# A change to a kernel

A Trainium2 kernel in raw Bass. Each change is traced through the code before it is run; then its result is given, and at the end why.

## The inputs

From the reference program:

~~~python
kernel_name = 'mk_conv_seq_d2_conv_nchw128_r4_8f1e76'
~~~

The reference program's inputs, by name, type and shape:

~~~text
x: float32 [8, 32, 32, 32]
L0_conv_ln1_g: float32 [32]
L0_conv_ln1_b: float32 [32]
L0_conv_scale: float32 [1]
L0_conv_q1: float32 [32, 32, 1, 1]
L0_conv_q3: float32 [32, 32, 3, 3]
L0_conv_k1: float32 [32, 32, 1, 1]
L0_conv_k3: float32 [32, 32, 3, 3]
L0_conv_v1: float32 [32, 32, 1, 1]
L0_conv_v3: float32 [32, 32, 3, 3]
L0_conv_o_w: float32 [32, 32, 1, 1]
L0_conv_ln2_g: float32 [32]
L0_conv_ln2_b: float32 [32]
L0_conv_g1: float32 [64, 32, 1, 1]
L0_conv_g3: float32 [64, 64, 3, 3]
L0_conv_i1: float32 [64, 32, 1, 1]
L0_conv_i3: float32 [64, 64, 3, 3]
L0_conv_r1: float32 [32, 64, 1, 1]
L1_conv_conv1_w: float32 [32, 32, 3, 3]
L1_conv_conv1_b: float32 [32]
L1_conv_conv2_w: float32 [32, 32, 3, 3]
L1_conv_conv2_b: float32 [32]
L1_conv_mask_w: float32 [32, 32, 3, 3]
L1_conv_mask_b: float32 [32]
L1_conv_q_w: float32 [32, 32, 1, 1]
L1_conv_q_b: float32 [32]
L1_conv_k_w: float32 [32, 32, 1, 1]
L1_conv_k_b: float32 [32]
L1_conv_v_w: float32 [32, 32, 1, 1]
L1_conv_v_b: float32 [32]
~~~

## The kernel

This version passes the check below. Parts that the changes do not touch are left out, as marked.

~~~python
from contextlib import ExitStack
import concourse.bass as bass
from concourse import mybir
F32 = mybir.dt.float32
BF16 = mybir.dt.bfloat16
ALU = mybir.AluOpType
ACT = mybir.ActivationFunctionType
AX = mybir.AxisListType
P = 128
B, C, H, W = 8, 32, 32, 32
PAIRS = B // 2
R = P // C
RH = H // R
BLK = RH * W
PW = W + 2
PLANE = (H + 2) * W
D = 4
EC = 64
EPS = 1e-5
# ... lines 20 to 22 left out
KH, KW = TH + 2, TW + 2
KEYS = KH * KW
TA, TB = RH // TH, W // TW
# ... lines 26 to 32 stand in the diff
V_END = V_OW + D * C
WD = W // D
SLOTS = D + 3
I_MEAN, I_SHIFT, I_MOMENT, I_WAIT, I_BLOCK_VAR, I_VAR, I_RSTD = range(7)
# ... lines 37 to 39 left out
        self.sem, self.counts, self.start = sem, counts, start
    def at(self, pair, k):
        assert k or self.start, self.sem
        return sum(self.counts[:pair]) + k + self.start
    def before(self, pair):
        return self.at(pair, 0)
    def done(self, pair):
        return self.at(pair, self.counts[pair])
def build(nc, x, shape_consts, vectors, w1_qkv, w3_qkv, w1_gi, w3_gi, conv_w, l1_qkv, r1_t, out):
    with ExitStack() as ctx:
        def sb(name, shape, dt=F32):
            return ctx.enter_context(nc.sbuf_tensor(name, shape, dt))
        def sem(name):
            return ctx.enter_context(nc.semaphore(name))
        signals = []
        def signal(name, per_pair, start=0):
            signals.append(Signal(sem(name), per_pair, start))
            return signals[-1]
        ps = ctx.enter_context(nc.psum_tensor("ps", [P, 8, BANK], F32))
        kc = sb("kc", [P, K_END])
        vec = sb("vec", [P, V_END])
        w1a = sb("w1a", [C, 3 * C])
# ... lines 62 to 68 stand in the diff
        w_bd = sb("w_bd", [P, 3, P])
        w_r1 = sb("w_r1", [P, 2, C])
        ident_bf = sb("ident_bf", [P, P], BF16)
# ... lines 72 to 75 left out
        neg_half = sb("neg_half", [P, 2 * RH])
        x_norm = sb("x_norm", [P, 2, BLK])
        x_res = sb("x_res", [P, 2, BLK])
        x1 = sb("x1", [P, 2, BLK])
        x2 = sb("x2", [P, 2, BLK])
        out_s = sb("out_s", [P, 2, BLK])
        ln1_out = sb("ln1_out", [P, SLOTS, 2, RH * WD])
# ... lines 83 to 93 stand in the diff
        v4 = sb("v4", [P, 2, BLK])
        sc_m = sb("sc_m", [P, 2 * D, C])
        sc_d = sb("sc_d", [P, 2 * D])
        sm = sb("sm", [P, 4, 2 * D])
        mix_p = sb("mix_p", [P, 2, D, C])
# ... lines 99 to 106 left out
        inorm_v = sb("inorm_v", [P, 7, 2])
# ... lines 108 to 117 left out
        p_t = sb("p_t", [P, UNITS // 2 * R, 2, TH * TW])
        out1 = sb("out1", [P, 2 * BLK])
        res = sb("res", [P, 2 * BLK])
        pv = sb("pv", [P, 2 * BLK])
        dif = sb("dif", [P, 2 * BLK])
# ... lines 123 to 135 stand in the diff
        copies[2] = {"dve": [(3, r) for r in range(R)], "act": [(2, r) for r in range(R)],
# ... lines 137 to 147 stand in the diff
        g_qkt_sb = signal("qkt_in_sbuf", 2)
        g_v4 = signal("v4_in_psum", 1, start=1)
        g_v4_sb = signal("v4_in_sbuf", 1)
# ... lines 151 to 155 left out
        g_x1 = signal("x1_done", 1)
        g_i = signal("gate_info_in_psum", 4, start=1)
# ... lines 158 to 194 left out
        x_dram, out_dram = [t.rearrange("n p m -> p n m") for t in (x, out)]
        def is_first(pair):
            return pair == 0
# ... lines 198 to 207 left out
        def plane(t):
            return t[:, :, :].rearrange("p i (y x) -> p i y x", x=W)
        def shift_copies(copy, src, planes, s, row_blocks):
            cut_left, cut_right = max(1 - s, 0), max(s - 1, 0)
            n = W - cut_left - cut_right
            for r in row_blocks:
                ins = copy(plane(planes)[C * s:C * s + C, :, 1 + RH * r:1 + RH * r + RH, cut_left:cut_left + n],
# ... lines 215 to 225 stand in the diff
            return ins
        def slots_free(engine, pair):
            if pair > 1:
                engine.wait_ge(g_v4.sem, g_v4.done(pair - 2))
        Z_LN1 = 4
        Z_PADS = Z_LN1 + 7
        W_QKV, W_ALL = 3, 8
        @block.sync
        def _(sp):
# ... lines 235 to 246 stand in the diff
                sp.dma_start(w_r1[EC * h:EC * h + EC, h, :], r1_t).then_inc(s_diag, 16)
            for g in signals:
                if g.start:
                    sp.sem_inc(g.sem, g.start)
            def ln1_planes(pair):
                slots_free(sp, pair)
                sp.wait_ge(g_ln[0].sem, g_ln[0].done(pair))
                for s, r in copies[pair]["dma"]:
                    sp.dma_start(slot_planes(pair, s, r), slots_of(s, r)).then_inc(planes_by["ln1"]["dma"].sem, 16)
            def halo(pair):
                sp.wait_ge(g_xm.sem, g_xm.done(pair))
                sp.dma_start(xm[C:P, :, 0, :], xm[0:P - C, :, RH, :]).then_inc(g_halo.sem, 16)
                sp.dma_start(xm[0:P - C, :, RH + 1, :], xm[C:P, :, 1, :]).then_inc(g_halo.sem, 16)
            def store(pair):
# ... lines 261 to 268 stand in the diff
                    sp.wait_ge(g_x1.sem, g_x1.done(pair - 1))
                load(x_res, g_x, pair)
            def step(pair, norm):
# ... lines 272 to 274 left out
                halo(pair)
                if norm:
                    ln1_planes(pair + 3)
# ... lines 278 to 284 stand in the diff
            load_res(1)
            ln1_planes(2)
            step(0, True)
            step(PAIRS - 3, False)
            but_last, last = PAIRS - 2, PAIRS - 1
# ... lines 290 to 293 left out
            sp.wait_ge(g_out.sem, g_out.done(last))
        @block.gpsimd
        def _(pool):
            nc.gpsimd.memset(neg_half[:, :], -0.5).then_inc(s_zero, 1)
# ... lines 298 to 303 stand in the diff
                nc.gpsimd.tensor_tensor(ln_s[n][:, 3, :], ln_s[n][:, 2, :], neg_half[:, :], ALU.pow)\
                  .then_inc(rs.sem, 1)
            def inorm_rstd(pair):
                pool.wait_ge(g_in.sem, g_in.at(pair, 7))
                nc.gpsimd.tensor_tensor(inorm_v[:, I_RSTD, :], inorm_v[:, I_VAR, :], neg_half[:, 0:2], ALU.pow)\
                  .then_inc(g_inr.sem, 1)
            def scaled_weights(pair):
# ... lines 311 to 317 stand in the diff
            def residual(pair):
                g = g_res
                pool.wait_ge(g_xm.sem, g_xm.at(pair, 1))
                pool.wait_ge(g_fin.sem, g_fin.before(pair))
                nc.gpsimd.tensor_tensor(omm[:, :], ones[:, :], msk[:, :], ALU.subtract).then_inc(g.sem, 1)
                pool.wait_ge(g_o1.sem, g_o1.done(pair))
                pool.wait_ge(g_x2.sem, g_x2.done(pair))
                nc.gpsimd.tensor_tensor(res[:, :], out1[:, :], flat(x2[:, :, :]), ALU.add).then_inc(g.sem, 1)
                pool.wait_ge(g.sem, g.at(pair, 1))
                nc.gpsimd.tensor_tensor(dif[:, :], omm[:, :], out1[:, :], ALU.mult).then_inc(g.sem, 1)
                pool.wait_ge(g.sem, g.at(pair, 3))
                nc.gpsimd.tensor_tensor(res[:, :], res[:, :], dif[:, :], ALU.subtract).then_inc(g.sem, 1)
            def final(pair):
                g = g_fin
                pool.wait_ge(g_pv_sb.sem, g_pv_sb.done(pair))
                nc.gpsimd.tensor_tensor(dif[:, :], pv[:, :], omm[:, :], ALU.mult).then_inc(g.sem, 1)
                pool.wait_ge(g.sem, g.at(pair, 1))
                pool.wait_ge(g_out.sem, g_out.before(pair))
                nc.gpsimd.tensor_tensor(flat(out_s[:, :, :]), dif[:, :], res[:, :], ALU.add).then_inc(g.sem, 1)
            def step(pair, norm):
                residual(pair)
                if norm:
                    rstd(0, pair + 3)
                rstd(1, pair + 2)
                inorm_rstd(pair + 1)
                scaled_weights(pair + 1)
                final(pair)
            def clear_rows(t, width):
# ... lines 346 to 353 stand in the diff
            clear_edges(sh_x2)
            clear_edges(sh_in)
            clear(xm)
# ... lines 357 to 363 stand in the diff
            rstd(0, 2)
            pool.wait_ge(s_diag, 16 * (1 + R + 2))
            rstd(1, 1)
# ... lines 367 to 369 left out
            step(PAIRS - 3, False)
            but_last, last = PAIRS - 2, PAIRS - 1
            residual(but_last)
            inorm_rstd(last)
            scaled_weights(last)
            final(but_last)
# ... lines 376 to 388 stand in the diff
                act.wait_ge(src_ready.sem, src_ready.done(pair))
                if name == "ln1":
                    slots_free(act, pair)
                    slot_copies(act_copy, pair, "act").then_inc(planes_by[name]["act"].sem, 1)
                else:
                    act.wait_ge(reader.sem, reader.before(pair))
                    shift_copies(act_copy, src, dst, 1, (R - 1,))
                    shift_copies(act_copy, src, dst, 2, range(R)).then_inc(planes_by[name]["act"].sem, 1)
            def qk_t_evac(pair, i):
                act.wait_ge(g_qkt.sem, g_qkt.at(pair, i + 1))
                act.wait_ge(g_gram.sem, g_gram.before(pair))
                nc.scalar.activation(qk_t[:, i, :], ps[:, i, :], ACT.Copy).then_inc(g_qkt_sb.sem, 1)
            def v4_evac(pair):
                act.wait_ge(g_v4.sem, g_v4.done(pair))
                act.wait_ge(g_y.sem, g_y.before(pair))
                nc.scalar.activation(v4[:, :, :].rearrange("p i m -> p (i m)"), ps[:, 2, :], ACT.Copy)\
                  .then_inc(g_v4_sb.sem, 1)
            def load_exp_table():
                nc.scalar.activation(table_in[:, :], vec[:, V_SCALE:V_SCALE + 1], ACT.Exp)
            def head_exp(pair):
                act.wait_ge(g_score.sem, g_score.at(pair, 5))
                nc.scalar.activation(sm[:, 2, :], sm[:, 1, :], ACT.Exp).then_inc(g_pexp.sem, 1)
            def gelu(pair, n):
                act.wait_ge(g_i.sem, g_i.at(pair, n + 1))
                act.wait_ge(g_gi.sem, g_gi.before(pair))
                nc.scalar.activation(gate[EC:P, n, :], ps[0:EC, GI_BANKS[n], :], ACT.Gelu).then_inc(g_gelu.sem, 1)
            def conv1_evac(pair, early=False):
                act.wait_ge(g_in.sem, g_in.at(pair, 1))
                act.wait_ge(g_act.sem, g_act.before(pair))
                nc.scalar.activation(hc[:, :, :].rearrange("p i m -> p (i m)"), ps[:, conv1_bank(early), :],
                                     ACT.Identity, bias=vec[:, V_BC1:V_BC1 + 1]).then_inc(g_c1_sb.sem, 1)
# ... lines 420 to 431 left out
            def q_evac(pair):
                act.wait_ge(g_q.sem, g_q.done(pair))
                act.wait_ge(g_s.sem, g_s.before(pair))
                for r in range(R // 2):
                    rows = slice(C * r, C * r + C)
# ... lines 437 to 445 left out
            def key_windows(pair):
                act.wait_ge(g_halo.sem, g_halo.done(pair))
                act.wait_ge(g_v.sem, g_v.before(pair))
                for ia in range(2 * TA):
                    i, a = ia // TA, ia % TA
                    for b in range(TB):
                        ins = nc.scalar.activation(
# ... lines 453 to 460 left out
            def probs_t(pair):
                act.wait_ge(g_pv.sem, g_pv.before(pair))
                for t in range(2):
                    act.wait_ge(g_t.sem, g_t.at(pair, t + 1))
                    for h in range(2):
                        rows = slice(KSLOT * h, KSLOT * h + KSLOT)
# ... lines 467 to 474 left out
            def ln1_planes(pair):
                planes("ln1", ln1_out, sh_ln1, g_ln[0], g_v4, pair)
# ... lines 477 to 482 left out
            def step(pair, norm):
# ... lines 484 to 502 left out
                if norm:
                    ln1_planes(pair + 3)
                gelu(pair + 1, 2)
                gelu(pair + 1, 3)
                probs_t(pair)
                x2_planes(pair + 1)
# ... lines 509 to 539 stand in the diff
            load_exp_table()
            squares(1, last)
            conv1_evac(but_last)
# ... lines 543 to 562 left out
            key_windows(last)
            window_exp(last)
            out1_evac(last, True)
# ... lines 566 to 577 stand in the diff
                for d in range(2):
                    nc.vector.tensor_copy(w_qk[:, :, d, :, :].rearrange("p y m o -> p m y o"), qk_f[:, d])\
                      .then_inc(s_wready, 1)
                nc.vector.tensor_copy(w_v[:, :, :], ps[:, 2, 0:3 * C].rearrange("p (y o) -> p y o", o=C))\
# ... lines 582 to 588 stand in the diff
                  .then_inc(s_wready, 1)
                dve.wait_ge(s_consts, 16)
                nc.vector.tensor_copy(ident_bf[:, :], kc[:, K_ID:K_ID + P]).then_inc(s_wready, 1)
                nc.vector.tensor_copy(win_bf[:, :], kc[:, K_WIN:K_END]).then_inc(s_wready, 1)
                dve.wait_ge(s_wready, W_ALL)
            def clear(*buffers):
                for t in buffers:
                    nc.vector.memset(t[:], 0.0).then_inc(s_late, 1)
            def ln_per_row(n, k):
# ... lines 598 to 603 stand in the diff
                nc.vector.reduce_sum(ln_s[n][:, 0, :], x3, AX.X).then_inc(g.sem, 1)
                dve.wait_ge(g.sem, g.at(pair, 1))
                nc.vector.scalar_tensor_tensor(out=ln_c[n][:, :, :], in0=ln_per_row(n, 0), scalar=1.0 / W, in1=x3,
                                               op0=ALU.mult, op1=ALU.subtract).then_inc(g.sem, 1)
                dve.wait_ge(g.sem, g.at(pair, 2))
                nc.vector.tensor_tensor(ln_d[n][:, :, :], ln_c[n][:, :, :], ln_per_col(2 * n), ALU.mult)\
                  .then_inc(g.sem, 1)
            def ln_var(n, pair):
                g, sq = g_ln[n], g_sq[n]
                dve.wait_ge(sq.sem, sq.done(pair))
                nc.vector.reduce_sum(ln_s[n][:, 1, :], ln_q[n][:, :, :], AX.X).then_inc(g.sem, 1)
                dve.wait_ge(g.sem, g.at(pair, 4))
                nc.vector.tensor_scalar(ln_s[n][:, 2, :], ln_s[n][:, 1, :], 1.0 / W, EPS, ALU.mult, ALU.add)\
                  .then_inc(g.sem, 1)
            def ln_apply(n, dst, name, pair):
                g, rs = g_ln[n], g_rs[n]
                dve.wait_ge(rs.sem, rs.done(pair))
# ... lines 621 to 624 left out
                by_col, centered = ln_per_col(2 * n + 1), ln_d[n][:, :, :]
                if n == 0:
                    to = dst[:, 1:1 + D, :, :].rearrange("p d i (y x) -> p d (i y) x", x=WD)
                    by_col, centered = [t.rearrange("p y (x d) -> p d y x", d=D) for t in (by_col, centered)]
                else:
                    to = dst[:, :, :].rearrange("p i (y x) -> p (i y) x", x=W)
                nc.vector.tensor_tensor(to, by_col, centered, ALU.subtract).then_inc(g.sem, 1)
            def ln1_neighbours(pair):
                g = g_ln[0]
                dve.wait_ge(g.sem, g.at(pair, 7))
                rows = ln1_out[:, :, :, :].rearrange("p d i (y x) -> p d (i y) x", x=WD)
                nc.vector.tensor_copy(rows[:, 0, :, 1:WD], rows[:, D, :, 0:WD - 1]).then_inc(g.sem, 1)
# ... lines 637 to 651 left out
            def ln1_center(pair):
                dve.wait_ge(g_xn.sem, g_xn.done(pair))
                ln_center(0, x_norm[:, :, :], pair)
            def ln1_apply(pair):
                ln_apply(0, ln1_out, "ln1", pair)
                ln1_neighbours(pair)
                planes("ln1", ln1_out, sh_ln1, g_ln[0], g_v4, pair)
# ... lines 659 to 708 left out
            def ln2_apply(pair):
                ln_apply(1, ln2_out, "ln2", pair)
                planes("ln2", ln2_out, sh_ln2, g_ln[1], g_i, pair)
# ... lines 712 to 816 left out
            def window_probs(pair):
                g = g_sm
                for h in range(2):
                    units = slice(UPB * h, UPB * h + UPB)
                    dve.wait_ge(g_we.sem, g_we.at(pair, h + 1))
                    nc.vector.reduce_sum(wsm[:, 1, units], prob[:, units, 0:KEYS], AX.X).then_inc(g.sem, 1)
# ... lines 823 to 828 left out
            def final(pair):
# ... lines 830 to 833 left out
                nc.vector.scalar_tensor_tensor(out=dif[:, :], in0=ps[:, 5, :], scalar=vec[:, V_BV:V_BV + 1],
                                               in1=omm[:, :], op0=ALU.add, op1=ALU.mult).then_inc(g.sem, 1)
                dve.wait_ge(g.sem, g.at(pair, 1))
                dve.wait_ge(g_out.sem, g_out.before(pair))
                nc.vector.tensor_tensor(flat(out_s[:, :, :]), dif[:, :], res[:, :], ALU.add).then_inc(g.sem, 1)
# ... lines 839 to 841 left out
            def step(pair, norm):
# ... lines 843 to 864 left out
                if norm:
                    ln1_apply(pair + 3)
                gated(pair + 1, 0)
                gated(pair + 1, 1)
# ... lines 869 to 900 stand in the diff
            x2_all(0)
            step(0, True)
            step(PAIRS - 3, False)
            but_last, last = PAIRS - 2, PAIRS - 1
# ... lines 905 to 933 left out
            window_softmax(last)
            window_probs(last)
            v_evac(last)
# ... lines 937 to 944 stand in the diff
                        at, q = 3 * C * (2 * d + m), C * (s + d)
                        nc.tensor.matmul(ps[q:q + C, 0, at:at + 3 * C], w1a[:, C * m:C * m + C],
                                         w3a[:, s, m, :], start=True, stop=True)
            for s in range(3):
# ... lines 949 to 957 stand in the diff
                for _ in range(n):
                    nc.tensor.matmul(ps[:, bank, at:BANK], busy[:, 0:P], busy[:, 0:BANK - at],
                                     start=True, stop=True)
            def block_conv(planes, bank, weight):
                for dy in range(3):
                    for r in range(R):
                        mm = nc.tensor.matmul(ps[C * r:C * r + C, bank, :], weight(dy),
                                              plane(planes)[:, :, RH * r + dy:RH * r + dy + RH, 0:W],
                                              start=(dy == 0), stop=(dy == 2))
                return mm
# ... lines 968 to 975 stand in the diff
                    for d in range(0, D, 2):
                        to = ps[:, i, 2 * P * h:2 * P * h + 2 * P]\
                            .rearrange("p (m d c) -> p d m c", m=2, d=D)[:, d:d + 2, :, :]
                        for dy in range(3):
                            y = H // 2 * h + dy
                            mm = nc.tensor.matmul(to, sh_ln1[pair % 2][:, d, i, WD * y:WD * y + P],
                                                  w_qk[:, dy, :, :, :].rearrange("p d m c -> p (d m c)"),
# ... lines 983 to 995 stand in the diff
                for i in range(2):
                    pe.wait_ge(g_qkt_sb.sem, g_qkt_sb.at(pair, i + 1))
                    t = qk_t[:, i, :].rearrange("p (h m k) -> p h m k", h=2, m=2)
                    for h in range(2):
                        mm = nc.tensor.matmul(ps[:, 3, P * i:P * i + P], t[:, h, 1, :], t[:, h, 0, :],
                                              start=(h == 0), stop=(h == 1))
                mm.then_inc(g_gram.sem, 1)
            def by_head(pair):
                pe.wait_ge(g_score.sem, g_score.at(pair, 2))
                nc.tensor.matmul(ps[:, 3, 2 * P:2 * P + 2 * D], kc[:, K_HEAD:K_HEAD + P], sc_d[:, :],
                                 start=True, stop=True).then_inc(g_rep.sem, 1)
            def attn_out(pair):
                pe.wait_ge(g_score.sem, g_score.done(pair))
                pe.wait_ge(g_v4_sb.sem, g_v4_sb.done(pair))
                for i in range(2):
                    mm = nc.tensor.matmul(ps[:, 3, BLK * i:BLK * i + BLK],
                                          mix[:, i, :, :].rearrange("p j o -> p (j o)"), v4[:, i, :],
                                          start=True, stop=True)
                mm.then_inc(g_y.sem, 1)
            def front_read(pair):
# ... lines 1016 to 1032 stand in the diff
                    mm = nc.tensor.matmul(ps[C * r:C * r + C, 1, :], w_r1[:, r // 2, :],
                                          gi[:, :, BLK * (r % 2):BLK * (r % 2) + BLK], start=True, stop=True)
                mm.then_inc(g_r1.sem, 1)
            def conv1(pair, early=False, busy_for=0):
# ... lines 1037 to 1040 left out
                block_conv(sh_x2, conv1_bank(early), lambda dy: w_conv[:, 0, dy, :]).then_inc(g_c1.sem, 1)
# ... lines 1042 to 1052 left out
            def refine_conv(k, bank):
                for i in range(2):
                    for dy in range(3):
                        for r in range(R):
                            mm = nc.tensor.matmul(ps[C * r:C * r + C, bank, BLK * i:BLK * i + BLK],
# ... lines 1058 to 1068 left out
            def window_q(pair):
                pe.wait_ge(g_xm.sem, g_xm.done(pair))
                for ia in range(2 * TA):
# ... lines 1072 to 1074 left out
                    mm = nc.tensor.matmul(ps[:, 4, P * ia:P * ia + P], w_bd[:, 0, :], rhs, start=True, stop=True)
                mm.then_inc(g_q.sem, 1)
            def window_k(pair, busy_for=0):
# ... lines 1078 to 1082 left out
                for i in range(2):
                    mm = nc.tensor.matmul(ps[:, 5 + i, 0:(RH + 2) * PW], w_bd[:, 1, :],
# ... lines 1085 to 1097 left out
            def window_scores(pair, busy_for=0):
# ... lines 1099 to 1101 left out
                for bank in range(2):
                    nc.tensor.matmul(ps[:, 5 + bank, 0:UPB * KEYS], ident_bf[:, :], win_bf[:, :],
                                     start=True, stop=False, skip_group_check=True)
                    for n in range(UPB):
                        u = UPB * bank + n
                        i, a, b = u // (TA * TB), u // TB % TA, u % TB
                        for r in range(0, R, 2):
                            mm = nc.tensor.matmul(ps[C * r:C * r + 2 * C, 5 + bank, KEYS * n:KEYS * n + KEYS],
# ... lines 1110 to 1112 left out
                    mm.then_inc(g_s.sem, 1)
            def probs_transposed(pair):
                for t in range(UNITS // 2):
# ... lines 1116 to 1118 left out
                    mm = nc.tensor.transpose(ps[:, (7, 4)[t // 4], P * (t % 4):P * (t % 4) + P],
                                             prob[:, 2 * t:2 * t + 2, :].rearrange("p u k -> p (u k)"),
                                             kc[:, K_ID:K_ID + P])
                    if t % 4 == 3:
                        mm.then_inc(g_t.sem, 1)
            def window_out(pair, busy_for=0):
                stay_busy(busy_for, 5)
                pe.wait_ge(g_t_sb.sem, g_t_sb.done(pair))
                for t in range(UNITS // 2):
                    i, a, b = t // (TA * TB // 2), t // (TB // 2) % TA, 2 * (t % (TB // 2))
                    for r in range(R):
                        o = ps[C * r:C * r + C, 5, :].rearrange("p (i a y b x) -> p i a b y x", i=2, a=TA, b=TB, x=TW)
                        mm = nc.tensor.matmul(o[:, i, a, b:b + 2, :, :], v_t[:, t, C * r:C * r + C],
                                              p_t[:, R * t + r, :, :].rearrange("p h m -> p (h m)"),
                                              start=True, stop=True)
                mm.then_inc(g_pv.sem, 1)
            def step(pair, norm):
# ... lines 1136 to 1145 left out
                by_head(pair + 2)
                conv2(pair)
                front_read(pair + 2)
                stay_busy(2 if norm else 5, 5)
                window_q(pair)
# ... lines 1151 to 1158 stand in the diff
                reduce_1(pair + 1)
# ... lines 1160 to 1192 stand in the diff
            attn_out(last)
            conv1(but_last, busy_for=2)
            stay_busy(6, 0)
            average_mean(but_last)
            stay_busy(1, 0)
# ... lines 1198 to 1207 stand in the diff
            window_scores(but_last)
            conv1(last, True)
            window_v(but_last)
            average_mean(last, True)
            stay_busy(1, 1)
# ... lines 1213 to 1260 left out
        "w3_qkv": np.stack([taps(L0[k]) for k in ("q3", "k3", "v3")], axis=2)
                    .transpose(1, 0, 2, 3, 4).reshape(C, 3, 3, 3 * C),
        "w1_gi": np.concatenate([L0[k].reshape(EC, C) for k in ("g1", "i1")], axis=1),
        "w3_gi": np.stack([taps(L0[k]) for k in ("g3", "i3")], axis=2)
                   .transpose(1, 0, 2, 3, 4).reshape(EC, 3, 2, 3 * EC),
        "conv_w": np.stack([taps(L1[k]).reshape(3 * C, 3, C) for k in ("conv1_w", "conv2_w", "mask_w")], axis=1),
# ... lines 1267 to 1279 left out
~~~

## The check

Each version is built for the chip and then run in the instruction-level simulator with its race detector on. The run must end, and the outputs must be finite and agree with the reference within bounds. A version can fail by a data race, a semaphore race, a deadlock, NaN or inf, wrong values, a read of memory that it has not written, or a refusal by the build. The simulator fills memory that was never written with NaN and refuses most reads of bytes that still belong to an earlier tile.

## Change 1, to the kernel above

~~~diff
--- before.py
+++ after.py
@@ -26,7 +26,7 @@
 UNITS = 2 * TA * TB
 UPB = UNITS // 2
 KSLOT = 64
-GI_BANKS = (1, 3, 2, 0)
+GI_BANKS = (1, 2, 0, 3)
 K_EQ, K_HEAD, K_SELJ, K_AVG, K_ID, K_WIN = 0, 32, 160, 164, 292, 420
 K_END = K_WIN + UPB * KEYS
 V_BC1, V_BC2, V_BM, V_BQ, V_BK, V_BV, V_SCALE, V_LN, V_OW = 0, 1, 2, 3, 4, 5, 6, 7, 7 + 4 * W
@@ -62,7 +62,7 @@
         w3a = sb("w3a", [C, 3, 3, 3 * C])
         w1b = sb("w1b", [EC, 2 * C])
         w3b = sb("w3b", [EC, 3, 2, 3 * EC])
-        w_conv = sb("w_conv", [P, 3, 3, C])
+        w_conv = sb("w_conv", [3 * C, 3, 3, C])
         w_qk = sb("w_qk", [P, 3, 2, 2, C])
         w_v = sb("w_v", [P, 3, C])
         w_gi = sb("w_gi", [3 * C, 3, 2, EC])
@@ -83,11 +83,11 @@
         ln2_out = sb("ln2_out", [P, 2, BLK])
         act_c = sb("act_c", [P, 2, BLK])
         act_in = sb("act_in", [P, 2, BLK])
-        w_in = sb("w_in", [P, 2, 2, 3, C])
+        w_in = sb("w_in", [3 * C, 2, 2, 3, C])
         sh_ln1 = [sb(f"sh_ln1_{n}", [P, D, 2, (H + 2) * WD]) for n in (1, 2)]
         sh_ln2 = sb("sh_ln2", [3 * C, 2, PLANE])
-        sh_x2 = sb("sh_x2", [P, 2, PLANE])
-        sh_in = sb("sh_in", [P, 2, PLANE])
+        sh_x2 = sb("sh_x2", [3 * C, 2, PLANE])
+        sh_in = sb("sh_in", [3 * C, 2, PLANE])
         ln_c, ln_d, ln_q = [[sb(f"{t}_{n}", [P, 2 * RH, W]) for n in (1, 2)] for t in ("ln_c", "ln_d", "ln_q")]
         ln_s = [sb(f"ln_s_{n}", [P, 4, 2 * RH]) for n in (1, 2)]
         qk_t = sb("qk_t", [P, 2, BANK])
@@ -123,13 +123,20 @@
         table_in = sb("table_in", [P, 1])
         busy = sb("busy", [P, BANK], BF16)
         s_consts, s_vec = sem("shape_consts_loaded"), sem("vectors_loaded")
-        s_w, s_diag = sem("fold_weights_loaded"), sem("other_weights_loaded")
+        s_w_qkv, s_w_gi = sem("qkv_weights_loaded"), sem("gate_info_weights_loaded")
+        s_diag, s_x0 = sem("other_weights_loaded"), sem("first_image_loaded")
         s_zero, s_zero_bd, s_late = sem("planes_cleared"), sem("weights_cleared"), sem("window_buffers_cleared")
         s_fold, s_wready = sem("folds_in_psum"), sem("constants_prepared")
         s_busy = sem("busy_operand_set")
         copies = [{"dve": [(3, r) for r in range(R)] + [(0, r) for r in range(R)],
                    "act": [(1, 3)] + [(2, r) for r in range(R)],
                    "dma": [(1, r) for r in range(3)]} for _ in range(PAIRS)]
+        image_copies = [{"dve": [(3, r) for r in range(R)] + [(0, r) for r in range(R)],
+                         "act": [(1, 2), (1, 3)] + [(2, r) for r in range(R)],
+                         "dma": [(1, r) for r in range(2)]},
+                        {"dve": [(3, r) for r in range(R)] + [(0, r) for r in range(3)],
+                         "act": [(1, 3)] + [(2, r) for r in range(R)],
+                         "dma": [(0, 3)] + [(1, r) for r in range(3)]}]
         copies[1] = {"dve": [(3, r) for r in range(R)] + [(0, 0), (0, 1)],
                      "act": [(1, 2), (1, 3)] + [(2, r) for r in range(R)],
                      "dma": [(0, 2), (0, 3), (1, 0), (1, 1)]}
@@ -137,11 +144,19 @@
                      "dma": [(s, r) for s in (0, 1) for r in range(R)]}
         g_xn = signal("x_for_norm_loaded", 16)
         g_x = signal("x_for_sum_loaded", 16)
-        g_ln = [signal("ln1_steps", 9), signal("ln2_steps", 7)]
-        g_sq = [signal("ln1_squares", 1), signal("ln2_squares", 1)]
-        g_rs = [signal("ln1_rstd", 1), signal("ln2_rstd", 1)]
+        later = [0] + [1] * (PAIRS - 1)
+        g_ln = [signal("ln1_steps", [9 * n for n in later]), signal("ln2_steps", 7)]
+        g_sq = [signal("ln1_squares", later), signal("ln2_squares", 1)]
+        g_rs = [signal("ln1_rstd", later), signal("ln2_rstd", 1)]
+        first = [1] + [0] * (PAIRS - 1)
+        g_im = [signal(f"ln1_image_{i}_steps", [9 * n for n in first]) for i in range(2)]
+        g_im_sq = [signal(f"ln1_image_{i}_squares", first) for i in range(2)]
+        g_im_rs = [signal(f"ln1_image_{i}_rstd", first) for i in range(2)]
+        image_planes_by = [{e: signal(f"ln1_image_{i}_planes_{e}", [n * (16 * len(c["dma"]) if e == "dma" else 1) for n in first])
+                            for e in ("dma", "dve", "act")} for i, c in enumerate(image_copies)]
         planes_by = {n: {e: signal(f"{n}_planes_{e}",
-                                   [16 * len(c["dma"]) for c in copies] if e == "dma" else 1, start=1)
+                                   [16 * len(c["dma"]) * (p > 0) for p, c in enumerate(copies)] if e == "dma"
+                                   else later if n == "ln1" else 1, start=1)
                          for e in (("dma",) if n == "ln1" else ()) + ("dve", "act")}
                      for n in ("ln1", "ln2", "x2", "in")}
         g_qkt = signal("qkt_in_psum", 2)
@@ -215,11 +230,15 @@
                            src[C * r:C * r + C, :, :].rearrange("p i (y x) -> p i y x", x=W)
                            [:, :, :, cut_right:cut_right + n])
             return ins
-        def slot_planes(pair, s, r):
+        def slot_planes(pair, s, r, images=slice(0, 2)):
             at = (1 + RH * r) * WD
-            return sh_ln1[pair % 2][C * s:C * s + C, :, :, at:at + RH * WD].rearrange("p d i m -> p (d i) m")
-        def slots_of(s, r):
-            return ln1_out[C * r:C * r + C, s:s + D, :, :].rearrange("p d i m -> p (d i) m")
+            return sh_ln1[pair % 2][C * s:C * s + C, :, images, at:at + RH * WD].rearrange("p d i m -> p (d i) m")
+        def slots_of(s, r, images=slice(0, 2)):
+            return ln1_out[C * r:C * r + C, s:s + D, images, :].rearrange("p d i m -> p (d i) m")
+        def image_slot_copies(copy, i, engine):
+            for s, r in image_copies[i][engine]:
+                ins = copy(slot_planes(0, s, r, slice(i, i + 1)), slots_of(s, r, slice(i, i + 1)))
+            return ins
         def slot_copies(copy, pair, engine):
             for s, r in copies[pair][engine]:
                 ins = copy(slot_planes(pair, s, r), slots_of(s, r))
@@ -235,12 +254,13 @@
             def load(dst, loaded, pair):
                 sp.dma_start(flat(dst[:, :, :]).unsqueeze(1), x_dram[:, bass.ts(pair, 1), :])\
                   .then_inc(loaded.sem, 16)
-            load(x_norm, g_xn, 0)
+            for i, loaded in enumerate((s_x0, g_xn.sem)):
+                sp.dma_start(x_norm[:, i:i + 1, :], x_dram[:, 0:1, BLK * i:BLK * i + BLK]).then_inc(loaded, 16)
             sp.dma_start(vec[:, :], vectors).then_inc(s_vec, 16)
-            sp.dma_start(w1b[:, :], w1_gi).then_inc(s_w, 16)
-            sp.dma_start(w3b[:, :, :, :], w3_gi).then_inc(s_w, 16)
-            sp.wait_ge(s_zero_bd, 3)
-            sp.dma_start(w_conv[0:3 * C, :, :, :], conv_w).then_inc(s_diag, 16)
+            sp.dma_start(w1b[:, :], w1_gi).then_inc(s_w_gi, 16)
+            sp.dma_start(w3b[:, :, :, :], w3_gi).then_inc(s_w_gi, 16)
+            sp.wait_ge(s_zero_bd, 2)
+            sp.dma_start(w_conv[:, :, :, :], conv_w).then_inc(s_diag, 16)
             for r in range(R):
                 sp.dma_start(w_bd[C * r:C * r + C, :, C * r:C * r + C], l1_qkv).then_inc(s_diag, 16)
             for h in range(2):
@@ -261,8 +281,14 @@
                 sp.wait_ge(g_fin.sem, g_fin.done(pair))
                 sp.dma_start(out_dram[:, bass.ts(pair, 1), :], flat(out_s[:, :, :]).unsqueeze(1))\
                   .then_inc(g_out.sem, 16)
+            def first_planes(i):
+                sp.wait_ge(g_im[i].sem, g_im[i].done(0))
+                for s, r in image_copies[i]["dma"]:
+                    sp.dma_start(slot_planes(0, s, r, slice(i, i + 1)), slots_of(s, r, slice(i, i + 1)))\
+                      .then_inc(image_planes_by[i]["dma"].sem, 16)
             def load_norm(pair):
-                sp.wait_ge(g_ln[0].sem, g_ln[0].at(pair - 1, 2))
+                for g in (g_im if pair == 1 else g_ln[0:1]):
+                    sp.wait_ge(g.sem, g.at(pair - 1, 2))
                 load(x_norm, g_xn, pair)
             def load_res(pair):
                 if not is_first(pair):
@@ -278,7 +304,8 @@
                 store(pair)
             load_norm(1)
             sp.wait_ge(s_zero, Z_LN1)
-            ln1_planes(0)
+            first_planes(0)
+            first_planes(1)
             load_res(0)
             ln1_planes(1)
             load_norm(2)
@@ -298,6 +325,11 @@
             nc.gpsimd.memset(ones[:, :], 1.0).then_inc(s_zero, 1)
             def clear(t, done=s_zero):
                 nc.gpsimd.memset(t[:], 0.0).then_inc(done, 1)
+            def first_rstd(i):
+                g, rs, rows = g_im[i], g_im_rs[i], slice(RH * i, RH * i + RH)
+                pool.wait_ge(g.sem, g.at(0, 5))
+                nc.gpsimd.tensor_tensor(ln_s[0][:, 3, rows], ln_s[0][:, 2, rows], neg_half[:, rows], ALU.pow)\
+                  .then_inc(rs.sem, 1)
             def rstd(n, pair):
                 g, rs = g_ln[n], g_rs[n]
                 pool.wait_ge(g.sem, g.at(pair, 5))
@@ -311,7 +343,7 @@
                 pool.wait_ge(g_inr.sem, g_inr.done(pair))
                 pool.wait_ge(g_c2.sem, g_c2.before(pair))
                 for i in range(2):
-                    by_channel = inorm_v[:, I_RSTD, i:i + 1].broadcast_to([P, 2 * 3 * C])
+                    by_channel = inorm_v[0:3 * C, I_RSTD, i:i + 1].broadcast_to([3 * C, 2 * 3 * C])
                     nc.gpsimd.tensor_tensor(w_in[:, i, :, :, :].rearrange("p k y o -> p (k y o)"),
                                             w_conv[:, 1:3, :, :].rearrange("p k y o -> p (k y o)"),
                                             by_channel, ALU.mult).then_inc(g_win.sem, 1)
@@ -346,8 +378,8 @@
                 nc.gpsimd.memset(t.rearrange("p n (y x) -> p n y x", x=width)[:, :, 0:H + 2:H + 1, :], 0.0)\
                   .then_inc(s_zero, 1)
             def clear_edges(t):
-                clear_rows(t[0:3 * C, :, :], W)
-                nc.gpsimd.memset(plane(t)[0:3 * C, :, 1:1 + H, 0:W:W - 1], 0.0).then_inc(s_zero, 1)
+                clear_rows(t[:, :, :], W)
+                nc.gpsimd.memset(plane(t)[:, :, 1:1 + H, 0:W:W - 1], 0.0).then_inc(s_zero, 1)
             for n in range(2):
                 clear_rows(sh_ln1[n][:, :, :, :].rearrange("p d i m -> p (d i) m"), WD)
             clear_edges(sh_ln2)
@@ -357,7 +389,8 @@
             clear(q_bd, s_late)
             clear(prob, s_late)
             pool.wait_ge(s_zero, 1)
-            rstd(0, 0)
+            first_rstd(0)
+            first_rstd(1)
             clear(p_t, s_late)
             rstd(0, 1)
             rstd(1, 0)
@@ -376,13 +409,20 @@
             residual(last)
         @block.scalar
         def _(act):
-            act.dma_start(w1a[:, :], w1_qkv).then_inc(s_w, 16)
-            act.dma_start(w3a[:, :, :, :], w3_qkv).then_inc(s_w, 16)
+            act.dma_start(w1a[:, :], w1_qkv).then_inc(s_w_qkv, 16)
+            act.dma_start(w3a[:, :, :, :], w3_qkv).then_inc(s_w_qkv, 16)
             act.dma_start(kc[:, :], shape_consts).then_inc(s_consts, 16)
             def squares(n, pair):
                 g, sq = g_ln[n], g_sq[n]
                 act.wait_ge(g.sem, g.at(pair, 2))
                 nc.scalar.activation(ln_q[n][:, :, :], ln_c[n][:, :, :], ACT.Square).then_inc(sq.sem, 1)
+            def first_squares(i):
+                g, sq, rows = g_im[i], g_im_sq[i], slice(RH * i, RH * i + RH)
+                act.wait_ge(g.sem, g.at(0, 2))
+                nc.scalar.activation(ln_q[0][:, rows, :], ln_c[0][:, rows, :], ACT.Square).then_inc(sq.sem, 1)
+            def first_planes(i):
+                act.wait_ge(g_im[i].sem, g_im[i].done(0))
+                image_slot_copies(act_copy, i, "act").then_inc(image_planes_by[i]["act"].sem, 1)
             def act_copy(o, i):
                 return nc.scalar.activation(o, i, ACT.Copy)
             def planes(name, src, dst, src_ready, reader, pair):
@@ -509,31 +549,33 @@
                 pv_evac(pair)
             act.wait_ge(s_vec, 16)
             load_exp_table()
-            squares(0, 0)
+            first_squares(0)
+            first_squares(1)
             act.wait_ge(s_zero, Z_LN1)
-            ln1_planes(0)
+            first_planes(0)
+            first_planes(1)
+            qk_t_evac(0, 0)
             squares(0, 1)
-            qk_t_evac(0, 0)
             qk_t_evac(0, 1)
+            head_exp(0)
+            v4_evac(0)
             ln1_planes(1)
-            v4_evac(0)
-            head_exp(0)
             squares(1, 0)
             qk_t_evac(1, 0)
+            squares(0, 2)
             qk_t_evac(1, 1)
             act.wait_ge(s_zero, Z_PADS)
             ln2_planes(0)
             v4_evac(1)
             head_exp(1)
-            squares(0, 2)
             gelu(0, 0)
+            ln1_planes(2)
             gelu(0, 1)
-            ln1_planes(2)
             gelu(0, 2)
             gelu(0, 3)
             x2_planes(0)
             act.wait_ge(s_wready, W_ALL)
-            act.wait_ge(s_late, 7)
+            act.wait_ge(s_late, 5)
             step(0, True)
             step(PAIRS - 3, False)
             but_last, last = PAIRS - 2, PAIRS - 1
@@ -566,12 +608,10 @@
             probs_t(last)
         @block.vector
         def _(dve):
-            for t in (w_bd, w_r1, w_conv, ps[:, 0, 0:12 * C], ps[:, 2, 0:3 * C]):
+            for t in (w_bd, w_r1, ps[:, 0, 0:12 * C], ps[:, 2, 0:3 * C]):
                 nc.vector.memset(t[:], 0.0).then_inc(s_zero_bd, 1)
             nc.vector.memset(ln1_out[:, :, :, :], 0.0).then_inc(s_zero_bd, 1)
             nc.vector.memset(busy[:, :], 1.0).then_inc(s_busy, 1)
-            nc.vector.memset(sh_x2[3 * C:P, :, :], 0.0).then_inc(s_late, 1)
-            dve.wait_ge(s_vec, 16)
             def folded_qkv():
                 dve.wait_ge(s_fold, 1)
                 qk_f = ps[:, 0, 0:12 * C].rearrange("p (d m y o) -> p d m y o", d=2, m=2, o=C)
@@ -582,7 +622,7 @@
                   .then_inc(s_wready, 1)
             def other_constants():
                 dve.wait_ge(s_fold, 2)
-                gi_f = ps[0:3 * C, 1, 0:6 * EC].rearrange("p (m y o) -> p m y o", m=2, o=EC)
+                gi_f = ps[0:3 * C, 6, 0:6 * EC].rearrange("p (m y o) -> p m y o", m=2, o=EC)
                 nc.vector.tensor_copy(w_gi[:, :, :, :].rearrange("p y m o -> p m y o"), gi_f).then_inc(s_wready, 1)
                 nc.vector.reciprocal(inv_scale[:, :], vec[:, V_SCALE:V_SCALE + 1]).then_inc(s_wready, 1)
                 nc.vector.tensor_scalar(half_bm[:, :], vec[:, V_BM:V_BM + 1], 0.5, None, ALU.mult)\
@@ -598,6 +638,48 @@
                 return ln_s[n][:, k, :].unsqueeze(2).broadcast_to([P, 2 * RH, W])
             def ln_per_col(k):
                 return vec[:, V_LN + W * k:V_LN + W * k + W].unsqueeze(1).broadcast_to([P, 2 * RH, W])
+            def first_per_row(k, i):
+                return ln_s[0][:, k, RH * i:RH * i + RH].unsqueeze(2).broadcast_to([P, RH, W])
+            def first_per_col(k):
+                return vec[:, V_LN + W * k:V_LN + W * k + W].unsqueeze(1).broadcast_to([P, RH, W])
+            def first_center(i):
+                g, rows = g_im[i], slice(RH * i, RH * i + RH)
+                dve.wait_ge(*((g_xn.sem, g_xn.done(0)) if i else (s_x0, 16)))
+                x3 = x_norm[:, i, :].rearrange("p (y x) -> p y x", x=W)
+                nc.vector.reduce_sum(ln_s[0][:, 0, rows], x3, AX.X).then_inc(g.sem, 1)
+                dve.wait_ge(g.sem, g.at(0, 1))
+                nc.vector.scalar_tensor_tensor(out=ln_c[0][:, rows, :], in0=first_per_row(0, i), scalar=1.0 / W,
+                                               in1=x3, op0=ALU.mult, op1=ALU.subtract).then_inc(g.sem, 1)
+            def first_var(i):
+                g, sq, rows = g_im[i], g_im_sq[i], slice(RH * i, RH * i + RH)
+                dve.wait_ge(sq.sem, sq.done(0))
+                nc.vector.reduce_sum(ln_s[0][:, 1, rows], ln_q[0][:, rows, :], AX.X).then_inc(g.sem, 1)
+                dve.wait_ge(g.sem, g.at(0, 3))
+                nc.vector.tensor_scalar(ln_s[0][:, 2, rows], ln_s[0][:, 1, rows], 1.0 / W, EPS, ALU.mult, ALU.add)\
+                  .then_inc(g.sem, 2)
+            def first_scale(i):
+                g, rows = g_im[i], slice(RH * i, RH * i + RH)
+                dve.wait_ge(g.sem, g.at(0, 2))
+                nc.vector.tensor_tensor(ln_d[0][:, rows, :], ln_c[0][:, rows, :], first_per_col(0), ALU.mult)\
+                  .then_inc(g.sem, 1)
+            def first_apply(i):
+                g, rs, rows = g_im[i], g_im_rs[i], slice(RH * i, RH * i + RH)
+                dve.wait_ge(g.sem, g.at(0, 6))
+                dve.wait_ge(rs.sem, rs.done(0))
+                nc.vector.tensor_tensor(ln_d[0][:, rows, :], ln_d[0][:, rows, :], first_per_row(3, i), ALU.mult)\
+                  .then_inc(g.sem, 1)
+                dve.wait_ge(g.sem, g.at(0, 7))
+                to = ln1_out[:, 1:1 + D, i, :].rearrange("p d (y x) -> p d y x", x=WD)
+                by_col, centered = [t.rearrange("p y (x d) -> p d y x", d=D)
+                                    for t in (first_per_col(1), ln_d[0][:, rows, :])]
+                nc.vector.tensor_tensor(to, by_col, centered, ALU.subtract).then_inc(g.sem, 1)
+                dve.wait_ge(g.sem, g.at(0, 8))
+                rows = ln1_out[:, :, i, :].rearrange("p d (y x) -> p d y x", x=WD)
+                nc.vector.tensor_copy(rows[:, 0, :, 1:WD], rows[:, D, :, 0:WD - 1])
+                nc.vector.tensor_copy(rows[:, D + 1:SLOTS, :, 0:WD - 1], rows[:, 1:SLOTS - D, :, 1:WD])\
+                  .then_inc(g.sem, 1)
+                dve.wait_ge(g.sem, g.done(0))
+                image_slot_copies(nc.vector.tensor_copy, i, "dve").then_inc(image_planes_by[i]["dve"].sem, 1)
             def ln_center(n, src, pair):
                 g = g_ln[n]
                 x3 = src.rearrange("p i (y x) -> p (i y) x", x=W)
@@ -869,32 +951,38 @@
                 gated(pair + 1, 2)
                 gated(pair + 1, 3)
                 x2_all(pair + 1)
-            ln1_center(0)
-            ln_var(0, 0)
-            dve.wait_ge(s_zero_bd, 6)
+            first_center(0)
+            first_center(1)
+            first_var(0)
+            dve.wait_ge(s_vec, 16)
+            first_scale(0)
+            first_var(1)
+            first_scale(1)
+            dve.wait_ge(s_zero_bd, 5)
             folded_qkv()
             dve.wait_ge(s_zero, Z_LN1)
-            ln1_apply(0)
+            first_apply(0)
+            first_apply(1)
             ln1_center(1)
             ln_var(0, 1)
             other_constants()
-            clear(sh_in[3 * C:P, :, :], ps[:, 4, :], ps[:, 7, :])
-            ln1_apply(1)
             head_scores(0)
             head_max(0)
             head_mix(0)
+            ln1_apply(1)
             ln2_center(0)
             ln_var(1, 0)
+            ln1_center(2)
+            clear(ps[:, 4, :], ps[:, 7, :])
             dve.wait_ge(s_zero, Z_PADS)
+            ln2_apply(0)
             head_scores(1)
-            ln2_apply(0)
+            ln_var(0, 2)
             head_max(1)
-            ln1_center(2)
             head_mix(1)
-            ln_var(0, 2)
-            dve.wait_ge(s_late, 7)
+            dve.wait_ge(s_late, 5)
+            ln1_apply(2)
             gated(0, 0)
-            ln1_apply(2)
             gated(0, 1)
             gated(0, 2)
             gated(0, 3)
@@ -937,8 +1025,8 @@
             final(last)
         @block.tensor
         def _(pe):
-            pe.wait_ge(s_w, 64)
-            pe.wait_ge(s_zero_bd, 5)
+            pe.wait_ge(s_w_qkv, 32)
+            pe.wait_ge(s_zero_bd, 4)
             for d in range(2):
                 for m in range(2):
                     for s in range(3):
@@ -949,9 +1037,10 @@
                 mm = nc.tensor.matmul(ps[C * s:C * s + C, 2, 0:3 * C], w1a[:, 2 * C:3 * C], w3a[:, s, 2, :],
                                       start=True, stop=True)
             mm.then_inc(s_fold, 1)
+            pe.wait_ge(s_w_gi, 32)
             for m in range(2):
                 for s in range(3):
-                    mm = nc.tensor.matmul(ps[C * s:C * s + C, 1, 3 * EC * m:3 * EC * m + 3 * EC],
+                    mm = nc.tensor.matmul(ps[C * s:C * s + C, 6, 3 * EC * m:3 * EC * m + 3 * EC],
                                           w1b[:, C * m:C * m + C], w3b[:, s, m, :], start=True, stop=True)
             mm.then_inc(s_fold, 1)
             def stay_busy(n, bank, at=0):
@@ -968,8 +1057,14 @@
             def planes_ready(name, pair):
                 for g in planes_by[name].values():
                     pe.wait_ge(g.sem, g.done(pair))
+            def image_planes_ready(i):
+                for g in image_planes_by[i].values():
+                    pe.wait_ge(g.sem, g.done(0))
             def qk(pair, i, halves=(0, 1)):
-                planes_ready("ln1", pair)
+                if is_first(pair):
+                    image_planes_ready(i)
+                else:
+                    planes_ready("ln1", pair)
                 if i == 1 and not is_first(pair):
                     pe.wait_ge(g_x2.sem, g_x2.before(pair - 1))
                 for h in halves:
@@ -983,13 +1078,14 @@
                                                   start=(dy == 0), stop=(dy == 2), skip_group_check=True)
                 if 1 in halves:
                     mm.then_inc(g_qkt.sem, 1)
-            def v_by_head(pair):
-                for dy in range(3):
+            def v_by_head(pair, rows=range(3)):
+                for dy in rows:
                     for d in range(D):
                         mm = nc.tensor.matmul(ps[C * d:C * d + C, 2, :], w_v[:, dy, :],
                                               sh_ln1[pair % 2][:, d, :, WD * dy:WD * dy + WD * H],
                                               start=(dy == 0), stop=(dy == 2))
-                mm.then_inc(g_v4.sem, 1)
+                if 2 in rows:
+                    mm.then_inc(g_v4.sem, 1)
             def gram(pair):
                 if not is_first(pair):
                     pe.wait_ge(g_x1.sem, g_x1.done(pair - 1))
@@ -1016,17 +1112,18 @@
                 pe.wait_ge(g_qkt_sb.sem, g_qkt_sb.done(pair))
                 pe.wait_ge(g_v4_sb.sem, g_v4_sb.done(pair))
                 pe.wait_ge(g_score.sem, g_score.at(pair, 3))
-            def gate_info(pair, i):
+            def gate_info(pair, n):
                 xs = plane(sh_ln2)
+                for dy in range(3):
+                    y = H // 2 * (n % 2) + dy
+                    mm = nc.tensor.matmul(ps[:, GI_BANKS[n], :], w_gi[:, dy, :, :].rearrange("p m o -> p (m o)"),
+                                          xs[:, n // 2, y:y + H // 2, 0:W], start=(dy == 0), stop=(dy == 2))
+                mm.then_inc(g_i.sem, 1)
+            def gate_info_image(pair, i):
                 planes_ready("ln2", pair)
                 pe.wait_ge(g_x1.sem, g_x1.done(pair))
-                for h in range(2):
-                    for dy in range(3):
-                        y = H // 2 * h + dy
-                        mm = nc.tensor.matmul(ps[:, GI_BANKS[2 * i + h], :],
-                                              w_gi[:, dy, :, :].rearrange("p m o -> p (m o)"),
-                                              xs[:, i, y:y + H // 2, 0:W], start=(dy == 0), stop=(dy == 2))
-                    mm.then_inc(g_i.sem, 1)
+                gate_info(pair, 2 * i)
+                gate_info(pair, 2 * i + 1)
             def reduce_1(pair):
                 pe.wait_ge(g_gi.sem, g_gi.done(pair))
                 for r in range(R):
@@ -1151,8 +1248,8 @@
                 window_k(pair, busy_for=4)
                 window_scores(pair, busy_for=3)
                 window_v(pair)
-                gate_info(pair + 1, 0)
-                gate_info(pair + 1, 1)
+                gate_info_image(pair + 1, 0)
+                gate_info_image(pair + 1, 1)
                 probs_transposed(pair)
                 if norm:
                     stay_busy(4, 6)
@@ -1160,33 +1257,37 @@
                 window_out(pair)
             pe.wait_ge(s_busy, 1)
             stay_busy(10, 5)
-            pe.wait_ge(g_ln[0].sem, g_ln[0].done(0))
+            for i in range(2):
+                if not i:
+                    pe.wait_ge(g_im[0].sem, g_im[0].done(0))
+                    stay_busy(3, 5)
+                    pe.wait_ge(s_wready, W_QKV)
+                qk(0, i)
+            gram(0)
+            v_by_head(0, (0,))
+            pe.wait_ge(s_consts, 16)
+            by_head(0)
+            v_by_head(0, (1, 2))
             stay_busy(4, 5)
-            pe.wait_ge(s_wready, W_QKV)
-            qk(0, 0)
-            pe.wait_ge(s_fold, 2)
-            pe.wait_ge(s_wready, W_QKV + 1)
-            qk(0, 1)
-            gram(0)
-            v_by_head(0)
-            pe.wait_ge(s_consts, 16)
+            attn_out(0)
             stay_busy(4, 5)
-            by_head(0)
             qk(1, 0)
-            attn_out(0)
             qk(1, 1)
             gram(1)
             v_by_head(1)
-            by_head(1)
-            stay_busy(14, 5)
-            front_read(1)
             pe.wait_ge(s_wready, W_ALL)
             pe.wait_ge(s_diag, 16 * (1 + R + 2))
+            planes_ready("ln2", 0)
+            pe.wait_ge(g_x1.sem, g_x1.done(0))
             gate_info(0, 0)
             gate_info(0, 1)
+            by_head(1)
+            front_read(1)
+            gate_info(0, 2)
+            gate_info(0, 3)
             stay_busy(4, 5)
             reduce_1(0)
-            pe.wait_ge(s_late, 7)
+            pe.wait_ge(s_late, 5)
             step(0, True)
             step(PAIRS - 3, False)
             but_last, last = PAIRS - 2, PAIRS - 1
@@ -1198,10 +1299,10 @@
             average_var(but_last)
             mask_conv(but_last, busy_for=22)
             conv2(but_last)
-            gate_info(last, 0)
+            gate_info_image(last, 0)
             window_q(but_last)
             window_k(but_last)
-            gate_info(last, 1)
+            gate_info_image(last, 1)
             pe.wait_ge(g_o1.sem, g_o1.done(but_last))
             stay_busy(4, 7)
             reduce_1(last)
~~~

### Trace

1. The diff, hunk by hunk.
 - `GI_BANKS` goes from (1, 3, 2, 0) to (1, 2, 0, 3).
 - `w_conv`, `w_in`, `sh_x2` and `sh_in` shrink to 96 partitions.
 - `s_w` splits into `s_w_qkv` and `s_w_gi`; `s_x0` and `image_copies` are new.
 - `g_ln[0]`, `g_sq[0]`, `g_rs[0]` and the ln1 `planes_by` count 0 for pair 0; `g_im*` and `image_planes_by` replace them.
 - `slot_planes` and `slots_of` take an image slice.
 - SP loads x in two halves, and waits `s_zero_bd` at 2 and `g_im` in `load_norm(1)`.
 - Pool gains `first_rstd`; the `w_in` operands and the edge clears follow the 96 rows.
 - ACT gains `first_squares` and `first_planes`; its start-up order changes and `s_late` becomes 5.
 - DVE drops three memsets, reads the gate fold from bank 6, gains the `first_*` functions and is reordered.
 - PE folds into bank 6, splits `v_by_head` and `gate_info`, and is reordered.

2. Start-up counts. `s_zero_bd`: `w_bd`, `w_r1` and two PSUM pieces give 4, and `ln1_out` gives 5. SP waits 2, PE 4, DVE 5; they agree. `s_late`: `q_bd`, `prob` and `p_t` on Pool plus banks 4 and 7 on DVE give 5. `s_w_qkv` and `s_w_gi` get two DMAs each, 32. All match.

3. 96-row operands. `w_conv[:, :, :, :]` is filled by one DMA, so no row stays unwritten. `clear_edges` covers the edges of the smaller planes on all 96 partitions. In `block_conv` both operands have 96 partitions from 0. `w_in` is `w_conv` multiplied by `inorm_v[0:3 * C, ...]`, also 96. This closes.

4. `g_im` values. For image 0, `first_center` gives 1 and 2, `first_var` gives 3 and then 5 (`.then_inc(g.sem, 2)`), `first_scale` 6, `first_apply` 7, 8 and 9. Pool waits 5, and the only route from 3 to 5 is the `tensor_scalar`, since `first_scale` follows it on DVE. The Trainium skill speaks of compute increments of 1; whether the builder objects to 2 is not printed. The first neighbour copy has no increment, but the next copy on the strict FIFO of VectorE carries one. No count fault.

5. Does the image split cover every slot? Image 0: DVE s=3 and s=0 all r; ACT (1,2), (1,3) and s=2; DMA (1,0), (1,1): 16 copies. Image 1: DVE s=3 and (0,0..2); ACT (1,3) and s=2; DMA (0,3) and (1,0..2): 16. DMA totals of 32 and 64 match `16 * len(c["dma"])`. `qk(0, i)` waits all three through `image_planes_ready(i)`.

6. Can `ln1_apply(1)` overwrite `ln1_out` while pair-0 copies still read it? The ln1 `planes_by` signals count nothing for pair 0, so they no longer help; lines 621 to 624 are left out. DVE now runs `head_scores(0)`, `head_max(0)` and `head_mix(0)` first. Their results feed from `gram(0)` and `by_head(0)`, which PE issues after `qk(0, 0)` and `qk(0, 1)` waited for both images' copies. The exact waits of the head functions are left out, but `by_head(0)` must have passed before `head_exp(0)` and `head_mix(0)` have input. That order protects `ln1_out`.

7. Fold bank. The gate fold now sits in bank 6, so dropping `s_fold` and `W_QKV + 1` before `qk(0, 1)` (bank 1) loses nothing. The next printed PE use of bank 6 is in `step`, after `pe.wait_ge(s_wready, W_ALL)`, which the DVE copy of `gi_f` precedes.

8. Deadlock walk. ACT `qk_t_evac(0, 0)` needs `qk(0, 0)`. `squares(0, 1)` needs `ln1_center(1)`, which follows `first_apply(1)` and SP's `load_norm(1)`. `head_exp(0)` precedes `v4_evac(0)`, and PE runs `by_head(0)` before `v_by_head(0, (1, 2))`, so neither waits in a circle. `attn_out(0)`, `qk(1, 0)`, `gram(1)` and `v_by_head(1)` then proceed. No cycle appears here. Splitting `v_by_head(0)` leaves bank 2 partial sums intact, since `by_head` writes bank 3.

9. PE after pair 1's attention front. Order: `v_by_head(1)`, the waits for `W_ALL`, `s_diag`, `planes_ready("ln2", 0)` and `g_x1.done(0)`, then `gate_info(0, 0)`, `gate_info(0, 1)`, `by_head(1)`, `front_read(1)`. `gate_info(0, 0)` writes `GI_BANKS[0]` = 1. Bank 1 held `qk(1, 1)`, and `gram(1)` waited `g_qkt_sb.at(1, 2)`, so it is free.

10. `gate_info(0, 1)` writes `GI_BANKS[1]` = 2, the full 16 x 32 = 512 columns. Bank 2 holds the output of `v_by_head(1)`, whose reader is ACT's `v4_evac(1)`: `ps[:, 2, :]` into `v4`. Is that read ordered before the overwrite? The wait that would do it is `pe.wait_ge(g_v4_sb.sem, g_v4_sb.done(pair))` in `front_read(1)`, which now stands after `gate_info(0, 1)`; formerly `front_read(1)` stood before both.

11. An indirect order? `planes_ready("ln2", 0)` needs ACT's `ln2_planes(0)`, but ACT issues that directly before `v4_evac(1)`, so it says nothing of the latter. DVE's ln2 copies and `g_x1.done(0)` belong to pair 0. `s_wready` and `s_diag` are start-up constants. None of these waits depends on `v4_evac(1)`. Only the three matmuls of `gate_info(0, 0)` stand between these waits and the write on PE.

12. The remaining places. `gate_info(0, 2)` to bank 0 and `gate_info(0, 3)` to bank 3 follow `front_read(1)`, which covers the evacuations and the scores. In `step`, `front_read(pair + 2)` precedes `gate_info_image(pair + 1, 0)`, so the new bank order is covered there. Only the prologue is exposed.

13. Weighing. The increment of 2 and the merging of a unit image dimension in `rearrange` are unconfirmed risks. The bank 2 conflict rests on printed lines: a ScalarE read and a TensorE write of the same bytes with no semaphore between. The Trainium skill's PSUM page says the hardware does not arbitrate such an access and raises a collision. The forecast is a data race on PSUM bank 2 between `v4_evac(1)` and `gate_info(0, 1)`.

Verdict before the run: it fails with a data race (chance of passing: 5 in 100).

### Result

The version failed with a data race.

~~~text
PsumBankConflict: PSUM bank conflict (core 0): Activation READ(ps) and the earlier PE WRITE(ps) both use PSUM bank 2, partitions 0-31, and nothing orders them: the earlier instruction is PE instruction #131 and engine Activation is only synchronized with PE instructions through #125.
Prior Instruction I-1649 :  PE Matmult out=[dt.float32@ps_set+1024:[[4096, 128], [1, 512]]] in=[dt.float32@sh_ln2_set+576:[[2176, 96], [1, 512]], dt.float32@w_gi_set+256:[[384, 96], [1, 128]]] start_tensor_calc=False stop_tensor_calc=True tile_size=(128, 128) tile_position=(0, 0)  update:S[gate_info_in_psum]++1
Current Instruction I-340 : ACT Activation wait:S[attn_out_in_psum]>=2 out=[dt.float32@v4_set:[[512, 128], [1, 512]]] in=[dt.float32@ps_set+1024:[[4096, 128], [1, 512]], 0, 1, 0] func=ActivationFunctionType.Copy  update:S[v4_in_sbuf]++1
~~~

## Trying a fix

Steps 10 and 11 found it: I-1649, PE #131, is `gate_info(0, 1)` writing bank 2; I-340 is `v4_evac(1)` reading it, synchronized only through PE #125. The write needs `g_v4_sb.done(1)` first. Moving `front_read(1)` earlier would also drag `by_head(1)` forward, so one wait suffices.

~~~diff
--- before.py
+++ after.py
@@ -1281,4 +1281,5 @@
             pe.wait_ge(g_x1.sem, g_x1.done(0))
             gate_info(0, 0)
+            pe.wait_ge(g_v4_sb.sem, g_v4_sb.done(1))
             gate_info(0, 1)
             by_head(1)
~~~

The added wait orders the bank 2 write after the ACT evacuation of pair 1. No circle is visible: `v4_evac(1)` needs `v_by_head(1)` and `attn_out(0)`, both earlier on PE, and ACT reaches it without any gate output. No count changes. The remaining risk is a second fault behind the first, above all the new `GI_BANKS` order against left-out lines of the steps and the tail. Chance of passing: 86 in 100.

The patched version passed the check.

The run confirms the one wait: the conflict is gone and nothing else fails under this check; the patched version was not run on a chip. The wait cures the fault and keeps the whole change. In return `gate_info(0, 1)`, and `by_head(1)` behind it in the queue, now wait until `v4_evac(1)` is done. That moving `front_read(1)` would drag `by_head(1)` forward rests on left-out head functions, so it is only likely.

## Why change 1 failed

The deciding rule comes from the message and from the Trainium skill's PSUM page: two engines on one bank and quadrant need an order between them. Before the change `front_read(1)` stood before both `gate_info` calls, and so before all four gate banks, and carried `pe.wait_ge(g_v4_sb.sem, g_v4_sb.done(pair))`. The result on a chip could be wrong too: it does not arbitrate, and V could be overwritten before it is read (not run).

The trace in hindsight. The forecast was right. Steps 10 and 11 decided it, and both hold.

Step 6 rested on left-out lines, the waits inside the head functions and in `ln_apply`. Step 12 judged the later code with much of the ending left out.

The patched version keeps the increment of 2 and the one-image slices, so both doubts of step 13 are settled for the build and the simulator, though not for a chip. The run also shows no other fault in the reordered start-up under this check.

To carry over. When a change renumbers PSUM banks or moves a group of waits behind some matmuls, check for each matmul that has a new bank or now stands ahead of those waits which bank it writes, who last reads that bank, and which remaining wait depends on that read.
